# Moving weight loads, weight preparation, the column list and the input checks to other points of the GNN kernel's schedule

A Trainium2 kernel in Tile, reviewed for correctness before it was run.

## The reference

~~~python
import numpy as np
import jax
import jax.numpy as jnp
def _softmax(x, axis=-1):
    return jax.nn.softmax(x, axis=axis)
def _gelu(x):
    return jax.nn.gelu(x, approximate=True)
def _silu(x):
    return jax.nn.silu(x)
def _sigmoid(x):
    return jax.nn.sigmoid(x)
def _layernorm(x, axis=-1, eps=1e-05):
    m = jnp.mean(x, axis=axis, keepdims=True)
    v = jnp.var(x, axis=axis, keepdims=True)
    return (x - m) / jnp.sqrt(v + eps)
def _scatter_add(tgt, idx, src, axis=0):
    return tgt.at[idx].add(src)
def _segment_sum(src, seg, n):
    return jax.ops.segment_sum(src, seg, n)
kernel_name = 'mk_gnn_resnorm_d1_gnn_r8_f4eb6c'
def setup_inputs(seed: int=0):
    np.random.seed(seed)
    _w = jnp.asarray
    def _rec_inputs():
        import jax
        import jax.numpy as jnp
        _gk = jax.random.key(seed)
        x = -0.0005121 + 1.001 * jax.random.normal(jax.random.fold_in(_gk, 1), (12500, 64), jnp.float32)
        src = jax.random.randint(jax.random.fold_in(_gk, 2), (200000,), 0, 12500, jnp.int32)
        dst = jnp.minimum((12500 * jax.random.uniform(jax.random.fold_in(_gk, 3), (200000,)) ** 2.0).astype(jnp.int32), 99999)
        _o = jnp.argsort(dst, stable=True)
        src = src[_o]
        dst = dst[_o]
        edge_attr_32 = 0.000216709 + 1.00012 * jax.random.normal(jax.random.fold_in(_gk, 12), (200000, 32), jnp.float32)
        return (x, src, dst, edge_attr_32)
    x, src, dst, edge_attr_32 = _rec_inputs()
    def _L0_gnn_setup():
        import jax, jax.numpy as jnp
        import numpy as np
        N_NODES = 6250
        N_EDGES = 100000
        D_NODE = 64
        D_EDGE = 32
        D_HID = 128
        def _mlp(x, W1, b1, W2, b2):
            return jax.nn.relu(x @ W1 + b1) @ W2 + b2
        key = jax.random.key(seed)
        ks = jax.random.split(key, 12)
        inp = {'nodes': jax.random.normal(ks[0], (N_NODES, D_NODE), dtype=jnp.float32), 'row': jax.random.randint(ks[1], (N_EDGES,), 0, N_NODES, dtype=jnp.int32), 'col': jax.random.randint(ks[2], (N_EDGES,), 0, N_NODES, dtype=jnp.int32), 'edge_features': jax.random.normal(ks[3], (N_EDGES, D_EDGE), dtype=jnp.float32)}
        d_in_msg = 2 * D_NODE + D_EDGE
        inp['mW1'] = jax.random.normal(ks[4], (d_in_msg, D_HID), dtype=jnp.float32) / np.sqrt(d_in_msg)
        inp['mb1'] = jnp.zeros((D_HID,), dtype=jnp.float32)
        inp['mW2'] = jax.random.normal(ks[5], (D_HID, D_NODE), dtype=jnp.float32) / np.sqrt(D_HID)
        inp['mb2'] = jnp.zeros((D_NODE,), dtype=jnp.float32)
        d_in_upd = 2 * D_NODE
        inp['uW1'] = jax.random.normal(ks[6], (d_in_upd, D_HID), dtype=jnp.float32) / np.sqrt(d_in_upd)
        inp['ub1'] = jnp.zeros((D_HID,), dtype=jnp.float32)
        inp['uW2'] = jax.random.normal(ks[7], (D_HID, D_NODE), dtype=jnp.float32) / np.sqrt(D_HID)
        inp['ub2'] = jnp.zeros((D_NODE,), dtype=jnp.float32)
        return inp
    _L0_gnn_all = _L0_gnn_setup()
    _L0_gnn_in = {k: v for k, v in _L0_gnn_all.items() if k in ('mW1', 'mb1', 'mW2', 'mb2', 'uW1', 'ub1', 'uW2', 'ub2')}
    del _L0_gnn_all
    return {'x': x, 'src': src, 'dst': dst, 'edge_attr_32': edge_attr_32, 'L0_gnn_mW1': _L0_gnn_in['mW1'], 'L0_gnn_mb1': _L0_gnn_in['mb1'], 'L0_gnn_mW2': _L0_gnn_in['mW2'], 'L0_gnn_mb2': _L0_gnn_in['mb2'], 'L0_gnn_uW1': _L0_gnn_in['uW1'], 'L0_gnn_ub1': _L0_gnn_in['ub1'], 'L0_gnn_uW2': _L0_gnn_in['uW2'], 'L0_gnn_ub2': _L0_gnn_in['ub2']}
def reference(x, src, dst, edge_attr_32, L0_gnn_mW1, L0_gnn_mb1, L0_gnn_mW2, L0_gnn_mb2, L0_gnn_uW1, L0_gnn_ub1, L0_gnn_uW2, L0_gnn_ub2):
    import jax
    import jax.numpy as jnp
    def _L0_gnn_ref(nodes, row, col, edge_features, mW1, mb1, mW2, mb2, uW1, ub1, uW2, ub2):
        import jax, jax.numpy as jnp
        import numpy as np
        N_NODES = 6250
        N_EDGES = 100000
        D_NODE = 64
        D_EDGE = 32
        D_HID = 128
        def _mlp(x, W1, b1, W2, b2):
            return jax.nn.relu(x @ W1 + b1) @ W2 + b2
        msg_in = jnp.concatenate([nodes[row], nodes[col], edge_features], axis=-1)
        messages = _mlp(msg_in, mW1, mb1, mW2, mb2)
        aggregated = jax.ops.segment_sum(messages, col, num_segments=nodes.shape[0])
        upd_in = jnp.concatenate([nodes, aggregated], axis=-1)
        return _mlp(upd_in, uW1, ub1, uW2, ub2)
    x = _layernorm(x + _L0_gnn_ref(x, src, dst, edge_attr_32, L0_gnn_mW1, L0_gnn_mb1, L0_gnn_mW2, L0_gnn_mb2, L0_gnn_uW1, L0_gnn_ub1, L0_gnn_uW2, L0_gnn_ub2), axis=-1)
    return x
_drawn_inputs = setup_inputs
def setup_inputs(seed=0):
    import zlib
    import numpy as np
    out = dict(_drawn_inputs(seed))
    spreads = {'L0_gnn_mb1': (0.0, 0.1),
     'L0_gnn_mb2': (0.0, 0.1),
     'L0_gnn_ub1': (0.0, 0.311),
     'L0_gnn_ub2': (0.0, 0.1)}
    factors = {}
    for name, (base, spread) in spreads.items():
        noise = np.random.default_rng([zlib.crc32(name.encode()), seed]).standard_normal(out[name].shape)
        drawn = base * np.exp(spread * noise) if base else spread * noise
        out[name] = jnp.asarray(drawn.astype(out[name].dtype))
    for name, factor in factors.items():
        out[name] = (out[name] * factor).astype(out[name].dtype)
    return out
~~~

## The kernel before

This version passed the check below.

Parts that the change does not touch are left out, as marked.

~~~python
from contextlib import ExitStack
import numpy as np
import concourse.bass as bass
import concourse.tile as tile
from concourse import mybir
from concourse.masks import make_identity
from concourse._compat import with_exitstack
F32 = mybir.dt.float32
I32 = mybir.dt.int32
AF = mybir.ActivationFunctionType
ALU = mybir.AluOpType
AX = mybir.AxisListType
ET = mybir.EngineType
P = 128
N, D, DE, DH = 12500, 64, 32, 128
E = 200000
EPS = 1e-5
NB = -(-N // P)
NPAD = NB * P
NT = -(-E // P)
SUB = 6
SUP = 12
NSUP = -(-NT // SUP)
NTP = NSUP * SUP
EPAD = NTP * P
NSUB = -(-NT // SUB)
WIN = 32
TPP = -(-NTP // P)
EBULK = TPP * P * P
PADDST = -100000
PADWIN = 1000000
EK, SK = (0, P - DE), (DE, DE + WIN)
ROWB = 9
XG = 8
AHEAD, EACH = 8, 4
NCH = 8
HB = NCH // 2
EARLY = NCH * P
GE = 26
BS = 11
ZEROS, ZFIRST = 16, 8
UB = 4
NCOL = (-(-N // P) + UB) * P
UN = 416
UW = 512
WIDE = 3
ONE = D - 1
LS = 8
# ... lines 49 to 54 left out
LISTS = [t for s in range(NSUP * SUP // SUB) for t in (listed(s) + [listed(s)[-1]] * LS)[:LS]]
XCOLS = NB * P
XBASE = 8320
U8 = mybir.dt.uint8
YBASE = XBASE + 4 * XCOLS
LEAD = 8
OFFS = 4
SBASE = (33556480, 33554432)
CBASE = 33566720
PACE = ((3, 0.474), (50, 0.501), (130, 0.479), (170, 0.465), (261, 0))
FINAL = 258
SUMMED = 255
def progress(s):
    return sum(r * max(0, min(s + 1, b) - a) for (a, r), (b, _) in zip(PACE, PACE[1:]))
COPIED = []
# ... lines 70 to 72 left out
LAST = 4 * (N - 1)
CHUNK = 8
# ... lines 75 to 86 left out
UPD = updates()
NODES = 32
SEL = SUP * WIN
ZTOP = 6 * SEL
YC = WIN + NODES * SUP // 2
UL = min(UB * P, -(-int(N * (1 - (UPD[-1] * SUB * P / E) ** 2) + WIN // 2) // 64) * 64)
UV = UN + WIN
assert UL <= UV
@with_exitstack
def gnn_kernel(ctx: ExitStack, tc: tile.TileContext, x1T, x, eT, e_rows, src, src_row, dst, dst_row, wlist, wrow, wnext, whalf,
               mW1, mb1, mW2, mb2, uW1, ub1, uW2, ub2, out):
    nc = tc.nc
    const = ctx.enter_context(tc.tile_pool(name="const", bufs=1))
    dram = ctx.enter_context(tc.tile_pool(name="dram", bufs=1, space=bass.MemoryType.DRAM))
    psum = ctx.enter_context(tc.tile_pool(name="psum", bufs=2, space=bass.MemoryType.PSUM))
    A = dram.tile([NPAD, DH], F32, name="tab_a")
    B = dram.tile([NPAD, DH], F32, name="tab_b")
    B0 = dram.tile([EARLY, DH], F32, name="tab_b0")
    BF = mybir.dt.bfloat16
    K = len(UPD)
    xtop = const.tile([P, XCOLS], F32, name="xtop")
    xbot = const.tile([P, XCOLS], F32, name="xbot")
    src_s = const.tile([P, NT], I32, name="src_s")
    lists = const.tile([P, len(LISTS)], I32, name="lists")
    wint, woff, wcnt = (lists[q:q + 1] for q in (0, 32, 64))
    past = const.tile([1, 1], F32, name="past")
    col_a = const.tile([P, 2, P, 2], I32, name="col_a")
    b1 = const.tile([P, DH], F32, name="b1")
    sums_s = [const.tile([P, UV], F32, name=f"sums_s{k}") for k in range(2)]
    xw = [const.tile([P, UB * P], F32, name=f"xw{k}") for k in range(2)]
    hT = const.tile([DH, UB * P], F32, name="hTu")
    rhs = [const.tile([P, SUP // 2, DH], F32, name=f"rhs{k}") for k in range(2)]
    operand = [const.tile([P, SUP // 2, P], F32, name=f"l{k}") for k in range(3)]
    w2 = const.tile([DH, D], F32, name="w2")
    b2c = const.tile([D, 1], F32, name="b2c")
    u1a = const.tile([D, DH], F32, name="u1a")
    ub1_s = const.tile([DH, 1], F32, name="ub1_s")
    u2 = const.tile([DH, D], F32, name="u2")
    u2c = const.tile([DH, D], F32, name="u2c")
    ux = const.tile([P, D], F32, name="ux")
    w2u = const.tile([DH, DH], F32, name="w2u")
    eps = const.tile([P, 1], F32, name="eps")
    ones = const.tile([P, 1], F32, name="ones")
    slot_i = const.tile([P, WIN], I32, name="slot_i")
    pidx_i = const.tile([P, 1], I32, name="pidx_i")
    pidx = const.tile([P, 1], F32, name="pidx")
    one = const.tile([P, 1], BF, name="one")
    band = const.tile([P, ZTOP + WIN], F32, name="band")
    w1a, w1b, ident, uz = (band[:, ZTOP - (q + 1) * DH:ZTOP - q * DH] for q in range(4))
    zero_b = band[:, ZTOP // 2:ZTOP // 2 + UW // 2].bitcast(BF)
    cpool = ctx.enter_context(tc.tile_pool(name="cpsum", bufs=1, space=bass.MemoryType.PSUM))
    cps = cpool.tile([P, YC + UB * D], F32, name="cps")
    slot = cps[:, :WIN]
    drc = const.tile([P, NT], F32, name="drc")
    flag_i = const.tile([1, 1], I32, name="flag_i")
    usup = const.tile([1, K], I32, name="usup")
    ustep = const.tile([1, K], I32, name="ustep")
    wh = const.tile([P, NTP // 2], I32, name="wh")
    wa = const.tile([SUP, NSUP], I32, name="wa")
    wb = const.tile([SUP, NSUP], I32, name="wb")
    rows = ctx.enter_context(tc.tile_pool(name="rows", bufs=ROWB))
    xg = {}
    def frees(s):
        a = (XG + 1) // 2 + s - XG - ROWB
        return min(2 * a + 1, XG - 1) if a < (XG + 1) // 2 else XG + a - (XG + 1) // 2
    def tiles(s):
        return range(s * SUB, min((s + 1) * SUB, NT))
    def gathered_tiles(s):
        return tiles(s)[:SUB - 2 * (s in COPIED)]
    def gather(s):
        if s >= XG or s % 2 == 0:
            buf = rows.tile([P, SUB, DH], F32, name="xg")
# ... lines 159 to 164 left out
        xg[s] = buf, a
        return [(s, i) for i in range(len(gathered_tiles(s)))]
    def fetch(unit, behind=None):
        s, i = unit
# ... lines 169 to 172 left out
        if behind is not None:
            tc.add_manual_dep(ins.ins, behind.ins.name,
                              mybir.DependencyInfo(mybir.DependencyClass.Sync, mybir.DependencyReason.DATA), reason="pace")
    with tc.tile_pool(name="work", bufs=2) as work, tc.manual_schedule():
        L, S, SB, xs, hs, pcs, sums = {}, {}, {}, {}, {}, {}, {}
        pt = psum.tile([P, SUB // 2, P], F32, name="pt", tag="sums")
# ... lines 179 to 186 left out
        def first_nodes(a, b):
            c = WIN + SUP // 2 * (a % NODES)
            nc.vector.tensor_scalar(cps[:, c:c + SUP // 2 * (b - a)], wh[:, SUP // 2 * a:SUP // 2 * b], pidx, None, op0=ALU.add)
        def select_rows(g):
            l = L[g]
            if g and g % NODES == 0:
                first_nodes(g, min(g + NODES, NSUP))
            c = WIN + SUP // 2 * (g % NODES)
            node = cps[:, c:c + SUP // 2]
# ... lines 196 to 199 left out
        def select(g):
            nt = min(SUP, NT - g * SUP)
            s = band[:, g % 3 * SEL:(g % 3 + 1) * SEL].rearrange("p (k w) -> p k w", w=WIN)
            nc.vector.tensor_tensor(s[:, :nt], slot.unsqueeze(1).broadcast_to([P, nt, WIN]),
                                    drc[:, g * SUP:g * SUP + nt].unsqueeze(2).broadcast_to([P, nt, WIN]),
                                    op=ALU.is_equal)
            S[g] = s
# ... lines 207 to 212 left out
        def whole(at):
            return 4 * -(-len(at) // 4)
        def windows(s):
            g = s // (SUP // SUB)
            n = shared(g)
            r = rhs[g % 2]
            tab, last = (B0, EARLY - WIN) if g < GE else (B, N - 1)
            at = [t for t in listed(s) if t < NT]
            skip = sum(t < s * SUB for t in at)
            if skip == len(at):
                return
            _, ws = nc.values_load_multi_w_load_instructions(
                wint[0:1, s * LS:s * LS + whole(at)], engines=[ET.SP], min_val=0, max_val=last,
# ... lines 226 to 231 left out
                    nc.sync.dma_start(r[SK[0]:SK[1] + WIN, k, :],
                                      tab[bass.ds(w, WIN), :].unsqueeze(0).broadcast_to([2, WIN, DH]))
        def transpose(s):
            a = xg.pop(s)[1]
            xt = sums_s[s % 2][:, :SUB // 2 * P].rearrange("p (k n) -> p k n", n=P)
            for k in range(SUB // 2):
                nc.tensor.transpose(pt[:, k, :], a[:, 2 * k:2 * k + 2].rearrange("p k d -> p (k d)"), ident)
            nc.scalar.copy(xt, pt)
            xs[s] = xt
        def columns_list():
            cols = work.tile([P, 2, 2, P], I32, name="cols", tag="tb", bufs=4)
            for r in range(2):
                n = min(P, NSUB - 1 - LEAD - r * P)
                v = src_row[:, ((LEAD + r * P) * SUB + SUB - 2) * P:]
                nc.sync.dma_start(cols[:n, r].rearrange("k b e -> k (b e)"),
                                  bass.AP(v.tensor, v.offset, [[SUB * P, n], [1, 2 * P]]))
                for b, base in enumerate((XBASE, YBASE)):
                    nc.vector.tensor_scalar(col_a[:n, r, :, b], cols[:n, r, b], 4.0, float(base), op0=ALU.mult, op1=ALU.add)
        x8, y8 = xtop.bitcast(U8), xbot.bitcast(U8)
        def portion(s, own):
            found = []
            for j, c in enumerate(COPIED):
                total = own(j)
                lo, hi = (min(max(int((progress(s + d) - j) * total / CHUNK + 1e-6) * CHUNK, 0), total) for d in (-1, 0))
                if lo < hi:
                    if c not in xc:
                        xc[c] = work.tile([P, P], F32, name="xc", bufs=3)
                    found.append((xc[c], c - LEAD, lo, hi, j))
            return found
        def addresses(k, a, m, engine):
            _, v = nc.values_load_multi_w_load_instructions(
                col_a[k % P:k % P + 1, k // P].rearrange("k e b -> k (e b)")[:, 2 * a:2 * m], engines=[engine], min_val=XBASE,
                max_val=YBASE + LAST, skip_runtime_bounds_check_because="sources are node numbers")
            v = [w.with_bounds(min_val=base, max_val=base + LAST, guaranteed_mod_val=0, out_of_modulus=4)
                 for w, base in zip(v, (XBASE, YBASE) * (m - a))]
            return [(e, x8[:, bass.ds(v[2 * (e - a)] - XBASE, 4)], y8[:, bass.ds(v[2 * (e - a) + 1] - YBASE, 4)])
                    for e in range(a, m)]
        def share(todo, part, of):
            c = CHUNK // 2
            n = max(int(len(todo) / of / c + 0.5), 1) * c
            todo = todo[part * n:(part + 1) * n if part + 1 < of else None]
            while todo:
                o, k, a = todo[0]
                m = min(len([t for t in todo if t[1] == k]), CHUNK // 2)
                todo = todo[m:]
                yield o, k, a, a + 2 * m
# ... lines 278 to 290 left out
        def parts(n):
            return [(slice(b, b + 1), (n - b + 1) // 2) for b in range(2) if n > b]
        def edge_part(s):
            n = len(tiles(s))
            g, j = divmod(s, SUP // SUB)
            pc = psum.tile([P, 2, 4, DH], F32, name="pc")[:, :, :SUB // 2]
            made = []
            for i in range(n):
# ... lines 299 to 302 left out
                ends = s >= SUMMED and i + 2 >= n
                done = nc.tensor.matmul(pc[:, b, k, :], L[g][q:q + 64, m, :], rhs[g % 2][q:q + 64, w, :],
                                 start=k == 0, stop=ends and not copied)
                if copied:
                    done = nc.tensor.matmul(pc[:, b, k, :], xc[s][q:q + 64], w1a[q:q + 64], start=False, stop=ends)
                made.append(done)
            pcs[s] = pc
            return made
        def node_part(s):
            n = len(tiles(s))
            added = None
            pc = pcs.pop(s)
            h = work.tile([P, 2, SUB // 2, DH], F32, name="h")
            if s < XG:
                xt = xs.pop(s)
                for i in range(n):
                    k, b = divmod(i, 2)
                    q = 64 * b
                    nc.tensor.matmul(pc[:, b, k, :], xt[q:q + 64, k, :], w1a[q:q + 64], start=False,
                                     stop=i + 2 >= n)
                nc.scalar.activation(h, pc, AF.Relu)
            else:
                a = xg.pop(s)[0].rearrange("p (b k) f -> p b k f", b=2)
                if s >= SUMMED:
                    added_here(s, n, h, a, pc)
                elif n == SUB:
                    m = SUB // 2 - (s in COPIED)
                    for b in range(2):
                        added = nc.tensor.matmul(pc[:, b, :m], ident, a[:, b, :m], start=False, stop=True)
                    late.append((h, pc))
            hs[s] = h
            return added
        def added_here(s, n, h, a, pc):
            m = SUB // 2 - (s in COPIED)
            blocks = [(slice(0, 2), m)] if n == SUB else parts(n)
            for b, m in blocks:
                nc.vector.tensor_tensor(h[:, b, :m], a[:, b, :m], pc[:, b, :m], op=ALU.add)
            for b, m in blocks:
                if n == SUB:
                    nc.vector.tensor_scalar(h[:, b, :m], h[:, b, :m], 0.0, None, op0=ALU.max)
                else:
                    nc.scalar.activation(h[:, b, :m], h[:, b, :m], AF.Relu)
            if n == SUB and m < SUB // 2:
                nc.vector.tensor_scalar(h[:, :, m:], pc[:, :, m:], 0.0, None, op0=ALU.max)
        late = []
        def positive():
            for h, pc in late:
                nc.vector.tensor_scalar(h, pc, 0.0, None, op0=ALU.max)
            late.clear()
        def opened(u):
            ps = psum.tile([DH, UW], F32, name="sums")
            pn = psum.tile([1, UW], F32, name="cnt", bufs=1)
            nc.tensor.matmul(ps, zero_b[:, :P], zero_b, start=True, stop=False)
            sums[u] = ps, pn
        def places(which, s, at, base):
            _, v = nc.values_load_multi_w_load_instructions(
                which[0:1, s * LS:s * LS + whole(at)], engines=[ET.PE], min_val=base, max_val=base + 4 * UN,
                skip_runtime_bounds_check_because="they are limited to this")
            return [w.with_bounds(min_val=base, max_val=base + 4 * UN, guaranteed_mod_val=0, out_of_modulus=4)
                    for w in v]
        def collect(s):
# ... lines 364 to 366 left out
            u = period[s]
            ends = s == NSUB - 1 or period[s + 1] != u
            if s == 0 or period[s - 1] != u:
                opened(u)
            ps, pn = sums[u]
            h = hs.pop(s)
            at = [t for t in listed(s) if t < NT]
            cs, ws = ([found[at.index(opener(t))] for t in tiles(s)]
                      for found in (places(wcnt, s, at, CBASE), places(woff, s, at, SBASE[u % 2])))
            pn8, ps8 = pn.bitcast(U8), ps.bitcast(U8)
            if s == 0 or period[s - 1] != u:
                nc.tensor.matmul(pn, zero_b[:, 0:1], zero_b, start=True, stop=False)
            for i in range(n):
                nc.tensor.matmul(pn8[:, bass.ds(cs[i] - CBASE, 4 * WIN)].bitcast(F32), one, SB[g][:, k0 + i, :, 1], start=False,
# ... lines 381 to 420 left out
        def from_nodes(u, pu=None):
            n = width(u)
            if pu is None:
                pu = psum.tile([DH, UW], F32, name="sums")[:, :n]
# ... lines 425 to 436 left out
        def squares(u):
            n = blocks(u)
            sq = work.tile([P, UB, D], F32, name="y")
# ... lines 440 to 442 left out
        def statistics(u):
            n = blocks(u)
            ss = work.tile([P, UB], F32, name="ss")
            nc.vector.tensor_reduce(ss[:, :n], sqs.pop(u)[:, :n], AX.X, ALU.add)
            mvs[u] = ss
        def deviation(u):
            n, ss = blocks(u), mvs.pop(u)
            sd = work.tile([P, UB], F32, name="sd")
            nc.scalar.activation(sd[:, :n], ss[:, :n], AF.Sqrt, bias=eps, scale=1.0 / D)
            sds[u] = sd
        def norm(u):
            n, y, sd = blocks(u), ys.pop(u), sds.pop(u)
            rs = work.tile([P, UB], F32, name="rs")
            nc.vector.reciprocal(rs[:, :n], sd[:, :n])
            o = work.tile([P, UB, D], F32, name="y")
# ... lines 458 to 463 left out
        WCH = 512
# ... lines 465 to 477 left out
        def spread(c):
            n = min(NCH, NB - c)
            return [(h, min(HB, n - HB * h)) for h in range(2) if n > HB * h]
        def columns_of(h, a, b, queue):
            m = min(b, NB // NCH)
            if m > a:
                queue.dma_start((yfull if h else xfull)[64 * h:64 * h + 64, a:m, HB * h:HB * h + HB],
# ... lines 485 to 492 left out
        def zeros(i, n, engine):
# ... lines 494 to 497 left out
            else:
                nc.scalar.activation(t, ident[:D, 0:1].broadcast_to([D, w]), AF.Copy, scale=0.0)
        def products(c, w):
            pb = psum.tile([P, 2, HB, DH], F32, name="pb", tag="pc")
            for i in range(HB):
                for h, m in spread(c):
                    if i < m:
                        nc.tensor.matmul(pb[:, h, i, :], (xbot if h else xtop)[64 * h:64 * h + 64, (c + HB * h + i) * P:(c + HB * h + i + 1) * P],
                                         w[64 * h:64 * h + 64], start=True, stop=True)
            return pb, work.tile([P, 2, HB, DH], F32, name="tb", bufs=4)
        def chunk_a(c):
            pb, tb = products(c, w1a)
            for h, m in spread(c):
                if h:
                    nc.vector.tensor_copy(tb[:, h, :m], pb[:, h, :m])
                else:
                    copied = nc.scalar.copy(tb[:, h, :m], pb[:, h, :m])
            n = min(NCH, NB - c)
            nc.sync.dma_start(Av[:, c:c + n, :], tb.rearrange("p h i f -> p (h i) f")[:, :n])
            return copied
        def chunk_b(c, into):
            pb, tb = products(c, w1b)
            n = min(NCH, NB - c)
            pf, tf = (t.rearrange("p h i f -> p (h i) f")[:, :n] for t in (pb, tb))
            nc.vector.tensor_tensor(tf, pf, b1.unsqueeze(1).broadcast_to([P, n, DH]), op=ALU.add)
            for v in into:
                nc.sync.dma_start(v[:, c:c + n, :], tf)
        def offsets():
# ... lines 526 to 529 left out
            while k < K:
                end = UPD[k + 1:] + [NSUB]
                d = end[0] - UPD[k]
                n = 1
# ... lines 534 to 544 left out
            yield
            for v in (woff[:, :NSUB * LS], ustep[:, 1:]):
                nc.vector.tensor_scalar(v, v, 0.0, float(UN), op0=ALU.max, op1=ALU.min)
                yield
            v = woff[:, :NSUB * LS]
            nc.vector.tensor_scalar(wcnt[:, :NSUB * LS], v, 4.0, float(CBASE), op0=ALU.mult, op1=ALU.add)
            yield
            nc.vector.tensor_scalar(v, v, 4.0, float(SBASE[0]), op0=ALU.mult, op1=ALU.add)
            yield
            for k, d, n in runs:
                if k % 2 == 0:
                    k, n = k + 1, n - 1
                if n > 0:
                    o = ov[:, UPD[k]:UPD[k] + n * d].rearrange("o (n d) t -> o n (d t)", n=n)[:, ::2]
                    nc.vector.tensor_scalar(o, o, float(SBASE[1] - SBASE[0]), None, op0=ALU.add)
                    if k % 4 == 0:
                        yield
        dst_s = drc.bitcast(I32)
        nc.scalar.dma_start(src_s[:, :64], src[:, :64])
        columns_of(0, 0, 1, nc.sync)
# ... lines 565 to 567 left out
        for a, b in ((1, 3), (3, 7), (7, 13)):
            columns_of(0, a, b, nc.sync)
            columns_of(1, a, b, nc.scalar)
            if a == 1:
                for h in range(2):
                    nc.sync.dma_start(w1b[64 * h:64 * h + D], mW1[D:2 * D, :])
                nc.scalar.dma_start(b1, mb1.rearrange("(o f) -> o f", o=1).broadcast_to([P, DH]))
        make_identity(nc, ident)
        nc.gpsimd.iota(slot_i, pattern=[[1, WIN]], base=0, channel_multiplier=0)
        nc.gpsimd.iota(pidx_i, pattern=[[0, 1]], base=-SK[0], channel_multiplier=1)
# ... lines 578 to 591 left out
            for r in rhs:
                for o in EK:
                    nc.sync.dma_start(r[o:o + DE], mW1[2 * D:, :].unsqueeze(1).broadcast_to([DE, SUP // 2, DH]))
        todo = list(range(2 * ZEROS))
        for _ in range(ZFIRST):
            zeros(todo.pop(0), ZEROS, nc.vector)
        for _ in range(2):
            zeros(todo.pop(0), ZEROS, nc.scalar)
        places_made = offsets()
        for k, c in enumerate(range(0, NB, NCH)):
            copied = chunk_a(c)
            for i, u in enumerate(first[:EACH]):
                fetch(u, None if i else copied)
            first = first[EACH:]
            for e in (nc.scalar, nc.vector):
                if todo:
                    zeros(todo.pop(0), ZEROS, e)
            if k == 0:
                nc.sync.dma_start(wint, wlist)
# ... lines 611 to 617 left out
            if k == 3:
                nc.vector.tensor_tensor(drc[:, :8 * SUP], dst_s[:, :8 * SUP], early, op=ALU.subtract)
                first_nodes(0, 8)
                w0 = wint[:, :GE * SUP // SUB * LS]
                nc.vector.tensor_scalar(past, w0[:, GE * SUP // SUB * LS - 1:], float(EARLY - WIN), None, op0=ALU.is_gt)
                nc.vector.tensor_scalar(w0, w0, float(EARLY - WIN), None, op0=ALU.min)
                constant_rows()
            if k == 4:
# ... lines 626 to 628 left out
                others((k - 5) * 2, (k - 5) * 2 + 4)
            if k in (5, 6):
                windows(k - 5)
            if k in (5, 7):
                g = (k - 5) // 2
                select_rows(g)
                load(g)
                select(g)
                counts(g)
            if k > 3:
                for _ in range(OFFS):
                    next(places_made, None)
        assert not todo
        for _ in places_made:
            pass
        columns_list()
        assert not first
        def rest(s):
            if s == 6:
                first_nodes(8, NODES)
            for stage, a in ((relative, s - 3), (absolute_load, s - 1)):
                if a in (0, 2, 4):
                    stage(8 * SUP + a // 2 * WCH, min(8 * SUP + (a // 2 + 1) * WCH, NT))
            if s == 2:
                halves(4 * SUP, NTP // 2)
            if s == BS:
                nc.sync.dma_start(wa, wrow.rearrange("o (p c) -> (o p) c", c=NSUP))
                nc.sync.dma_start(wb, wnext.rearrange("o (p c) -> (o p) c", c=NSUP))
                nc.scalar.dma_start(w2, mW2)
                nc.scalar.dma_start(u1a, uW1[D:2 * D, :])
                nc.scalar.dma_start(b2c, mb2.rearrange("(f o) -> f o", o=1))
                nc.vector.memset(uz[:D], 0.0)
                nc.vector.memset(ux[:D], 0.0)
                nc.vector.memset(eps, EPS)
                nc.vector.memset(ones, 1.0)
                nc.vector.tensor_copy(ux[D:], ident[D:, D:])
                nc.scalar.dma_start(uz[D:], uW1[0:D, :])
                nc.scalar.dma_start(ux[ONE:ONE + 1], ub2.rearrange("(o f) -> o f", o=1))
                nc.scalar.dma_start(ub1_s, ub1.rearrange("(f o) -> f o", o=1))
                nc.scalar.dma_start(u2, uW2)
            elif s == BS + 2:
                weights()
                checks()
        def weights():
            pw = psum.tile([D, DH], F32, name="pw", tag="pc")
            nc.tensor.transpose(pw, w2, ident)
            w2T = work.tile([D, DH], F32, name="w2T", bufs=1)
            nc.vector.tensor_copy(w2T, pw)
            pw2 = psum.tile([DH, DH], F32, name="pw2", tag="pc")
            nc.tensor.matmul(pw2, w2T, u1a, start=True, stop=True)
            nc.vector.tensor_copy(w2u, pw2)
            pw3 = psum.tile([1, DH], F32, name="pw3", tag="pc")
            nc.tensor.matmul(pw3, b2c, u1a, start=True, stop=True)
            nc.vector.tensor_copy(uz[0:1, :], pw3)
            for i, (v, w) in enumerate(((u2, u2c), (ux, ux))):
                mean = work.tile([P, 1], F32, name=f"mean{i}", bufs=1)
                nc.vector.tensor_reduce(mean, v, AX.X, ALU.add)
                nc.vector.tensor_scalar(mean, mean, 1.0 / D, None, op0=ALU.mult)
                nc.vector.tensor_scalar(w, v, mean, None, op0=ALU.subtract)
        def checks():
            mm = work.tile([P, 4], F32, name="mm", bufs=1)
            r = E - (NT - 1) * P
            nc.vector.tensor_reduce(mm[:, 0:1], drc, AX.X, ALU.max)
            nc.vector.tensor_reduce(mm[:, 1:2], drc[:, :NT - 1], AX.X, ALU.min)
            nc.vector.tensor_tensor(mm[:r, 1:2], mm[:r, 1:2], drc[:r, NT - 1:], op=ALU.min)
            back = work.tile([SUP, NSUP], F32, name="back", bufs=1)
            nc.vector.tensor_tensor(back, wb, wa, op=ALU.is_lt)
            nc.vector.memset(mm[:, 2:3], 0.0)
            nc.vector.tensor_reduce(mm[:SUP, 2:3], back, AX.X, ALU.add)
            nc.vector.tensor_scalar(mm[:, 0:1], mm[:, 0:1], float(WIN - 1), None, op0=ALU.is_gt)
            nc.vector.tensor_scalar(mm[:, 1:2], mm[:, 1:2], 0.0, None, op0=ALU.is_lt)
            nc.vector.tensor_reduce(mm[:, 3:4], mm[:, 0:3], AX.X, ALU.add)
            pf = psum.tile([1, 1], F32, name="pf", tag="pc")
            nc.tensor.matmul(pf, mm[:, 3:4], ones, start=True, stop=True)
            uf = work.tile([1, K + 1], F32, name="uf", bufs=1)
            nc.vector.tensor_copy(uf[:, :K], usup)
            nc.vector.memset(uf[:, K:], float(N))
            gap = work.tile([1, K + 1], F32, name="gap", bufs=1)
            nc.vector.tensor_tensor(gap[:, :K], uf[:, 1:], uf[:, :-1], op=ALU.subtract)
            nc.vector.tensor_scalar(gap[:, :K - 1], gap[:, :K - 1], float(UN), None, op0=ALU.is_gt)
            nc.vector.tensor_scalar(gap[:, K - 1:K], gap[:, K - 1:K], float(min(UN, UL)), None, op0=ALU.is_gt)
            nc.vector.tensor_copy(gap[:, K:], past)
            bad = work.tile([1, 1], F32, name="bad", bufs=1)
            nc.vector.tensor_reduce(bad, gap, AX.X, ALU.add)
            nc.vector.tensor_tensor(flag_i, pf, bad, op=ALU.add)
        due = {(UPD[u + 1] if u + 1 < K else NSUB) + 1: u for u in range(K)}
        period = [max(u for u in range(K) if UPD[u] <= s) for s in range(NSUB)]
        transpose(0)
        edge_part(0)
        gathered = XG
        chunks = list(range(0, NB, NCH))
        for s in range(FINAL):
            g, j = divmod(s, SUP // SUB)
            units = []
            while gathered < NSUB and frees(gathered) < s and gathered <= s + XG:
                units += gather(gathered)
                gathered += 1
            paced = s > 0 and s + 1 < NSUB and 0 < len(units) <= SUB
            for u in units[:1] if paced else units:
                fetch(u)
            units = units[1:] if paced else []
            def earlier(n):
                return next((u for d, u in due.items() if u + 2 < K and s - d == n and (n < 2 or u + 3 < K)), None)
            windows(s + 2)
            added = node_part(s)
# ... lines 734 to 790 left out
                fetch(u)
            if earlier(4) is not None:
                store(earlier(4))
        assert FINAL == UPD[K - 1] == NSUB - 3 and gathered == NSUB and not units and not late
        windows(FINAL + 2)
        node_part(FINAL)
        collect(FINAL - 1)
        close_counts(K - 2)
        close_sums(K - 2)
        residual(K - 3)
        squares(K - 3)
        columns(K - 1)
        edge_part(FINAL + 1)
        statistics(K - 3)
        deviation(K - 3)
        update(K - 2)
        activated(K - 2)
        node_part(FINAL + 1)
        norm(K - 3)
        store(K - 3)
        collect(FINAL)
        carry(K - 1)
        edge_part(FINAL + 2)
        node_part(FINAL + 2)
        residual(K - 2)
        squares(K - 2)
        statistics(K - 2)
        deviation(K - 2)
        collect(FINAL + 1)
        norm(K - 2)
        store(K - 2)
        collect(FINAL + 2)
        close_counts(K - 1)
        close_sums(K - 1)
        from_nodes(K - 1)
        update(K - 1)
        activated(K - 1)
        residual(K - 1)
        squares(K - 1)
        statistics(K - 1)
        deviation(K - 1)
        norm(K - 1)
        store(K - 1)
    flag = nc.values_load(flag_i[0:1, 0:1], min_val=0, max_val=2 * EBULK,
                          skip_runtime_bounds_check_because="a count of edges")
    with tc.If(flag > 0), tc.tile_pool(name="gen", bufs=1) as up:
        b2 = up.tile([P, D], F32, name="b2")
        nc.sync.dma_start(b2, mb2.rearrange("(o f) -> o f", o=1).broadcast_to([P, D]))
        ub2_s = up.tile([P, D], F32, name="ub2_s")
        nc.sync.dma_start(ub2_s, ub2.rearrange("(o f) -> o f", o=1).broadcast_to([P, D]))
        u1 = up.tile([P, DH], F32, name="u1")
        nc.sync.dma_start(u1[:D], uW1[D:2 * D, :])
        nc.sync.dma_start(u1[D:], uW1[0:D, :])
        agg = dram.tile([NPAD + P, D], F32, name="agg")
        ZCH = 11
        zero = up.tile([P, ZCH * D], F32, name="zero")
# ... lines 847 to 849 left out
        wab = up.tile([P, DH], F32, name="wab")
        nc.sync.dma_start(wab, mW1[:2 * D, :])
        we = up.tile([DE, DH], F32, name="we")
        nc.sync.dma_start(we, mW1[2 * D:, :])
        down_i = up.tile([P, P], I32, name="down_i")
        nc.gpsimd.iota(down_i, pattern=[[-1, P]], base=P, channel_multiplier=0)
        down = up.tile([P, P], F32, name="down")
        nc.vector.tensor_copy(down, down_i)
        part_i = up.tile([P, 1], I32, name="part_i")
        nc.gpsimd.iota(part_i, pattern=[[0, 1]], base=NPAD, channel_multiplier=1)
        spare = up.tile([P, 1], F32, name="spare")
        nc.vector.tensor_copy(spare, part_i)
        first = up.tile([P, 1], F32, name="first")
        nc.vector.tensor_scalar(first, spare, -1.0, float(NPAD + P), op0=ALU.mult, op1=ALU.add)
        with tc.For_i(0, NT, 1) as t:
            ix = up.tile([P, 2], I32, name="ix")
            nc.sync.dma_start(ix[:, 0:1], src[:, bass.ds(t, 1)])
            nc.sync.dma_start(ix[:, 1:2], dst[:, bass.ds(t, 1)])
            di = up.tile([P, P], I32, name="di")
            nc.sync.dma_start(di, dst_row[:, bass.ds(t * P, P)].broadcast_to([P, P]))
            er = up.tile([P, DE], F32, name="er")
            nc.sync.dma_start(er, e_rows[bass.ds(t * P, P), :])
            real = up.tile([P, 1], F32, name="real")
            nc.vector.tensor_scalar(real, ix[:, 1:2], 0.0, None, op0=ALU.is_ge)
            safe = up.tile([P, 1], F32, name="safe")
            nc.vector.tensor_scalar(safe, ix[:, 1:2], 0.0, None, op0=ALU.max)
            di2 = up.tile([P, 1], I32, name="di2")
            nc.vector.tensor_copy(di2, safe)
            rows = up.tile([P, 2, D], F32, name="rows")
# ... lines 879 to 881 left out
            px = psum.tile([P, P], F32, name="px", tag="sums")
            nc.tensor.transpose(px, rows.rearrange("p k d -> p (k d)"), ident)
            xx = up.tile([P, P], F32, name="xx")
            nc.vector.tensor_copy(xx, px)
            pe = psum.tile([DE, P], F32, name="pe", tag="sums")
            nc.tensor.transpose(pe, er, ident)
            ee = up.tile([DE, P], F32, name="ee")
            nc.vector.tensor_copy(ee, pe)
            pc = psum.tile([P, DH], F32, name="pcg", tag="pc")
            nc.tensor.matmul(pc, xx, wab, start=True, stop=False)
            nc.tensor.matmul(pc, ee, we, start=False, stop=True)
            hb = up.tile([P, DH], F32, name="hb")
            nc.vector.tensor_tensor(hb, pc, b1, op=ALU.add)
            h = up.tile([P, DH], F32, name="hg")
            nc.scalar.activation(h, hb, AF.Relu)
            sel = up.tile([P, P], F32, name="selg")
            nc.vector.tensor_tensor(sel, di, ix[:, 1:2].broadcast_to([P, P]), op=ALU.is_equal)
            wd = up.tile([P, P], F32, name="wd")
            nc.vector.tensor_tensor(wd, sel, down, op=ALU.mult)
            m = up.tile([P, 1], F32, name="m")
            nc.vector.tensor_reduce(m, wd, AX.X, ALU.max)
            lead = up.tile([P, 1], F32, name="lead")
            nc.vector.tensor_tensor(lead, m, first, op=ALU.is_equal)
            nc.vector.tensor_tensor(lead, lead, real, op=ALU.mult)
            row = up.tile([P, 1], F32, name="row")
            nc.vector.tensor_tensor(row, safe, spare, op=ALU.subtract)
            nc.vector.tensor_tensor(row, row, lead, op=ALU.mult)
            io = up.tile([P, 1], I32, name="io")
            nc.vector.tensor_tensor(io, row, spare, op=ALU.add)
            ph = psum.tile([P, P], F32, name="phg", tag="cnt", bufs=1)
            nc.tensor.matmul(ph, h, sel, start=True, stop=True)
            mT = up.tile([P, P], F32, name="mT")
            nc.scalar.copy(mT, ph)
            po = psum.tile([P, D], F32, name="po", tag="sums")
            nc.tensor.matmul(po, sel, b2, start=True, stop=False)
            nc.tensor.matmul(po, mT, w2, start=False, stop=True)
            msg = up.tile([P, D], F32, name="msg")
            nc.vector.tensor_copy(msg, po)
            nc.gpsimd.indirect_dma_start(
                out=agg[:, :], out_offset=bass.IndirectOffsetOnAxis(ap=io[:, 0:1], axis=0),
                in_=msg, in_offset=None, compute_op=ALU.add)
        with tc.For_i(0, NB, 1) as c:
            ax = up.tile([P, 2, D], F32, name="ax")
            nc.sync.dma_start(ax[:, 0, :], agg[bass.ds(c * P, P), :])
            nc.sync.dma_start(ax[:, 1, :], x[bass.ds(c * P, P), :])
            pa = psum.tile([P, P], F32, name="pa", tag="sums")
            nc.tensor.transpose(pa, ax.rearrange("p k d -> p (k d)"), ident)
            aT = up.tile([P, P], F32, name="aT")
            nc.vector.tensor_copy(aT, pa)
            ph = psum.tile([DH, P], F32, name="phu", tag="pc")
            nc.tensor.matmul(ph, u1, aT, start=True, stop=True)
            hT = up.tile([DH, P], F32, name="hT")
            nc.scalar.activation(hT, ph, AF.Relu, bias=ub1_s)
            pu = psum.tile([P, D], F32, name="pug", tag="sums")
            nc.tensor.matmul(pu, hT, u2, start=True, stop=True)
            y = up.tile([P, D], F32, name="y")
            nc.vector.tensor_tensor(y, ax[:, 1], pu, op=ALU.add)
            nc.vector.tensor_tensor(y, y, ub2_s, op=ALU.add)
            st = up.tile([P, nc.vector.BN_STATS_DIM], F32, name="st")
            nc.vector.bn_stats(out=st, in_=y)
            mv = up.tile([P, nc.vector.BN_AGGR_DIM], F32, name="mv")
            nc.vector.bn_aggr(out=mv, in_=st)
            sd = up.tile([P, 1], F32, name="sd")
            nc.scalar.activation(sd, mv[:, 1:2], AF.Sqrt, bias=eps)
            rs = up.tile([P, 1], F32, name="rs")
            nc.vector.reciprocal(rs, sd)
            o = up.tile([P, D], F32, name="o")
            nc.vector.tensor_scalar(o, y, mv[:, 0:1], rs, op0=ALU.subtract, op1=ALU.mult)
            nc.sync.dma_start(out[bass.ds(c * P, P), :], o)
def kernel(x, src, dst, edge_attr_32, L0_gnn_mW1, L0_gnn_mb1, L0_gnn_mW2, L0_gnn_mb2,
# ... lines 952 to 985 left out
    args = [nc.dram_tensor(k, v.shape, mybir.dt.from_np(v.dtype), kind="ExternalInput").ap()
            for k, v in arrays.items()]
    args.append(nc.dram_tensor("out_0", (NCOL, D), F32, kind="ExternalOutput").ap())
# ... lines 989 to 993 left out
~~~

## The change

The change evens out work over the hand-ordered schedule. The small weight DMAs are issued one per chunk while table A is built, so the derived weights can be made at step 1 instead of step 13. The column list is fetched at chunk 8 and converted at chunk 11, so its DMA latency is hidden. The checks that choose the general path are split: the cheap node checks stay at step 13, while the two long reductions over `drc` and the final flag move into gaps of the tail.

~~~diff
--- before.py
+++ after.py
@@ -237,15 +237,19 @@
             for k in range(SUB // 2):
                 nc.tensor.transpose(pt[:, k, :], a[:, 2 * k:2 * k + 2].rearrange("p k d -> p (k d)"), ident)
             nc.scalar.copy(xt, pt)
             xs[s] = xt
-        def columns_list():
+        def columns_asked():
             cols = work.tile([P, 2, 2, P], I32, name="cols", tag="tb", bufs=4)
             for r in range(2):
                 n = min(P, NSUB - 1 - LEAD - r * P)
                 v = src_row[:, ((LEAD + r * P) * SUB + SUB - 2) * P:]
                 nc.sync.dma_start(cols[:n, r].rearrange("k b e -> k (b e)"),
                                   bass.AP(v.tensor, v.offset, [[SUB * P, n], [1, 2 * P]]))
+            return cols
+        def columns_list(cols):
+            for r in range(2):
+                n = min(P, NSUB - 1 - LEAD - r * P)
                 for b, base in enumerate((XBASE, YBASE)):
                     nc.vector.tensor_scalar(col_a[:n, r, :, b], cols[:n, r, b], 4.0, float(base), op0=ALU.mult, op1=ALU.add)
         x8, y8 = xtop.bitcast(U8), xbot.bitcast(U8)
         def portion(s, own):
@@ -597,8 +601,11 @@
             zeros(todo.pop(0), ZEROS, nc.vector)
         for _ in range(2):
             zeros(todo.pop(0), ZEROS, nc.scalar)
         places_made = offsets()
+        weight_loads = {2: (w2, mW2), 3: (u1a, uW1[D:2 * D, :]), 4: (b2c, mb2.rearrange("(f o) -> f o", o=1)),
+                        5: (uz[D:], uW1[0:D, :]), 6: (ux[ONE:ONE + 1], ub2.rearrange("(o f) -> o f", o=1)),
+                        7: (ub1_s, ub1.rearrange("(f o) -> f o", o=1)), 8: (u2, uW2)}
         for k, c in enumerate(range(0, NB, NCH)):
             copied = chunk_a(c)
             for i, u in enumerate(first[:EACH]):
                 fetch(u, None if i else copied)
@@ -634,15 +641,27 @@
                 select_rows(g)
                 load(g)
                 select(g)
                 counts(g)
+            if k == 1:
+                nc.vector.memset(uz[:D], 0.0)
+                nc.vector.memset(ux[:D], 0.0)
+                nc.vector.memset(eps, EPS)
+                nc.vector.memset(ones, 1.0)
+                nc.vector.tensor_copy(ux[D:], ident[D:, D:])
+            if k in weight_loads:
+                o, i = weight_loads[k]
+                nc.scalar.dma_start(o, i)
+            if k == 8:
+                cols = columns_asked()
+            if k == 11:
+                columns_list(cols)
             if k > 3:
                 for _ in range(OFFS):
                     next(places_made, None)
         assert not todo
         for _ in places_made:
             pass
-        columns_list()
         assert not first
         def rest(s):
             if s == 6:
                 first_nodes(8, NODES)
@@ -653,23 +672,12 @@
                 halves(4 * SUP, NTP // 2)
             if s == BS:
                 nc.sync.dma_start(wa, wrow.rearrange("o (p c) -> (o p) c", c=NSUP))
                 nc.sync.dma_start(wb, wnext.rearrange("o (p c) -> (o p) c", c=NSUP))
-                nc.scalar.dma_start(w2, mW2)
-                nc.scalar.dma_start(u1a, uW1[D:2 * D, :])
-                nc.scalar.dma_start(b2c, mb2.rearrange("(f o) -> f o", o=1))
-                nc.vector.memset(uz[:D], 0.0)
-                nc.vector.memset(ux[:D], 0.0)
-                nc.vector.memset(eps, EPS)
-                nc.vector.memset(ones, 1.0)
-                nc.vector.tensor_copy(ux[D:], ident[D:, D:])
-                nc.scalar.dma_start(uz[D:], uW1[0:D, :])
-                nc.scalar.dma_start(ux[ONE:ONE + 1], ub2.rearrange("(o f) -> o f", o=1))
-                nc.scalar.dma_start(ub1_s, ub1.rearrange("(f o) -> f o", o=1))
-                nc.scalar.dma_start(u2, uW2)
+            elif s == 1:
+                weights()
             elif s == BS + 2:
-                weights()
-                checks()
+                nodes_checked()
         def weights():
             pw = psum.tile([D, DH], F32, name="pw", tag="pc")
             nc.tensor.transpose(pw, w2, ident)
             w2T = work.tile([D, DH], F32, name="w2T", bufs=1)
@@ -684,33 +692,36 @@
                 mean = work.tile([P, 1], F32, name=f"mean{i}", bufs=1)
                 nc.vector.tensor_reduce(mean, v, AX.X, ALU.add)
                 nc.vector.tensor_scalar(mean, mean, 1.0 / D, None, op0=ALU.mult)
                 nc.vector.tensor_scalar(w, v, mean, None, op0=ALU.subtract)
-        def checks():
-            mm = work.tile([P, 4], F32, name="mm", bufs=1)
-            r = E - (NT - 1) * P
-            nc.vector.tensor_reduce(mm[:, 0:1], drc, AX.X, ALU.max)
-            nc.vector.tensor_reduce(mm[:, 1:2], drc[:, :NT - 1], AX.X, ALU.min)
-            nc.vector.tensor_tensor(mm[:r, 1:2], mm[:r, 1:2], drc[:r, NT - 1:], op=ALU.min)
+        mm = work.tile([P, 4], F32, name="mm", bufs=1)
+        bad = work.tile([1, 1], F32, name="bad", bufs=1)
+        def nodes_checked():
             back = work.tile([SUP, NSUP], F32, name="back", bufs=1)
             nc.vector.tensor_tensor(back, wb, wa, op=ALU.is_lt)
             nc.vector.memset(mm[:, 2:3], 0.0)
             nc.vector.tensor_reduce(mm[:SUP, 2:3], back, AX.X, ALU.add)
-            nc.vector.tensor_scalar(mm[:, 0:1], mm[:, 0:1], float(WIN - 1), None, op0=ALU.is_gt)
-            nc.vector.tensor_scalar(mm[:, 1:2], mm[:, 1:2], 0.0, None, op0=ALU.is_lt)
-            nc.vector.tensor_reduce(mm[:, 3:4], mm[:, 0:3], AX.X, ALU.add)
-            pf = psum.tile([1, 1], F32, name="pf", tag="pc")
-            nc.tensor.matmul(pf, mm[:, 3:4], ones, start=True, stop=True)
             uf = work.tile([1, K + 1], F32, name="uf", bufs=1)
             nc.vector.tensor_copy(uf[:, :K], usup)
             nc.vector.memset(uf[:, K:], float(N))
             gap = work.tile([1, K + 1], F32, name="gap", bufs=1)
             nc.vector.tensor_tensor(gap[:, :K], uf[:, 1:], uf[:, :-1], op=ALU.subtract)
             nc.vector.tensor_scalar(gap[:, :K - 1], gap[:, :K - 1], float(UN), None, op0=ALU.is_gt)
             nc.vector.tensor_scalar(gap[:, K - 1:K], gap[:, K - 1:K], float(min(UN, UL)), None, op0=ALU.is_gt)
             nc.vector.tensor_copy(gap[:, K:], past)
-            bad = work.tile([1, 1], F32, name="bad", bufs=1)
             nc.vector.tensor_reduce(bad, gap, AX.X, ALU.add)
+        def largest():
+            nc.vector.tensor_reduce(mm[:, 0:1], drc, AX.X, ALU.max)
+        def smallest():
+            nc.vector.tensor_reduce(mm[:, 1:2], drc[:, :NT - 1], AX.X, ALU.min)
+        def flagged():
+            r = E - (NT - 1) * P
+            nc.vector.tensor_tensor(mm[:r, 1:2], mm[:r, 1:2], drc[:r, NT - 1:], op=ALU.min)
+            nc.vector.tensor_scalar(mm[:, 0:1], mm[:, 0:1], float(WIN - 1), None, op0=ALU.is_gt)
+            nc.vector.tensor_scalar(mm[:, 1:2], mm[:, 1:2], 0.0, None, op0=ALU.is_lt)
+            nc.vector.tensor_reduce(mm[:, 3:4], mm[:, 0:3], AX.X, ALU.add)
+            pf = psum.tile([1, 1], F32, name="pf", tag="pc")
+            nc.tensor.matmul(pf, mm[:, 3:4], ones, start=True, stop=True)
             nc.vector.tensor_tensor(flag_i, pf, bad, op=ALU.add)
         due = {(UPD[u + 1] if u + 1 < K else NSUB) + 1: u for u in range(K)}
         period = [max(u for u in range(K) if UPD[u] <= s) for s in range(NSUB)]
         transpose(0)
@@ -796,8 +807,9 @@
         node_part(FINAL)
         collect(FINAL - 1)
         close_counts(K - 2)
         close_sums(K - 2)
+        largest()
         residual(K - 3)
         squares(K - 3)
         columns(K - 1)
         edge_part(FINAL + 1)
@@ -806,8 +818,9 @@
         update(K - 2)
         activated(K - 2)
         node_part(FINAL + 1)
         norm(K - 3)
+        smallest()
         store(K - 3)
         collect(FINAL)
         carry(K - 1)
         edge_part(FINAL + 2)
@@ -823,8 +836,9 @@
         close_counts(K - 1)
         close_sums(K - 1)
         from_nodes(K - 1)
         update(K - 1)
+        flagged()
         activated(K - 1)
         residual(K - 1)
         squares(K - 1)
         statistics(K - 1)
~~~

## The check

The check is the build for the chip, then a run in the instruction-level simulator with its race detector on. The run must end, and the outputs must be finite and agree with the reference within bounds. The ways it can end:

A. it passes
B. a data race: two accesses to the same memory (SBUF, PSUM or DRAM) that nothing orders, a PSUM bank conflict among them
C. a semaphore race: a wait that different increments can meet, or an increment or clear that is not ordered with a wait and can change what the wait sees
D. deadlock or hang: instructions wait on each other for ever, whether the build finds the cycle, the simulator stops, or the run times out
E. NaN or inf turns up in an output or on the way
F. wrong values: finite, but they differ from the reference by more than the check allows
G. a read of memory that was never written or still holds another tile's data, or an access out of bounds
H. the build refuses the kernel: no space, an operand or instruction that the hardware rules do not allow, or a check of the builder such as low-precision accumulation
I. the chip stops the program with an error

## The review, before the run

**`cols` in tag "tb" (least trusted).** It has `bufs=4`, is first written at k == 8 and last read by `columns_list(cols)` at k == 11.
- NB = 98 and NCH = 8 give 13 chunks, k = 0..12, so both branches run and `cols` is bound before use.
- Each `chunk_a` takes one "tb" tile at the top of its trip. Between the write and the last read those are k = 9, 10 and 11: three tiles plus `cols` fill four slots exactly. The k = 12 tile comes after the read in program order.
- Even strict rotation therefore gives no cycle. Slots taken from a free pool leave more room.
- `chunk_b` also takes "tb". The fresh `chunks` list before the step loop, and the `EARLY` table of one chunk, suggest that only chunk 0 runs in this loop. Its call is in left-out lines. An extra tile would matter only under strict rotation.
- Rows read are `[:n]`, n = 128 and 124, the same as those loaded.

**`uz` inside `band`.** ZTOP = 2304, so `uz` is columns 1792..1919.
- `select` uses 0..1151, `zero_b` 1152..1407, `ident` 1920..2047, `w1b` 2048..2175 and `w1a` 2176..2303. Nothing shown overlaps.
- The memset now runs at k == 1 and the DMA of `uz[D:]` at k == 5. A left-out temporary placed in `uz` before step 11 would now be overwritten; `early` is the only candidate. No shown line puts it there.

**`ux`.** The memset of `ux[:D]` and the copy from `ident` come at k == 1, the DMA of row `ONE` at k == 6, and the in-place mean subtraction in `weights()`. The write order is the old one, and Tile orders the overlaps.

**`weights()` at step 1.** `w2`, `u1a`, `b2c`, `uz`, `ux` and `u2` are all issued by k == 8, before the step loop. `rest(1)` is called, because `absolute_load` already depends on s − 1 = 0.
- `pw`, `pw2` and `pw3` share tag "pc", two slots of two banks. For s < XG, `node_part` reads its `pc` immediately by `activation(h, pc, AF.Relu)`, so at most the next step's `pc` is live. The same call fitted at step 13, where `late` could hold a tile longer.
- Written-bits: the next `edge_part` starts each bank with `start=k == 0` over 128 partitions, which clears what `pw` set.

**Split checks.** `mm` and `bad` have their own tags with `bufs=1`, so a long life blocks nobody.
- Column 2 of `mm` is written at step 13, column 0 by `largest`, column 1 by `smallest`. `flagged` then reads 0:3, so every byte has been written on all 128 partitions.
- `drc` is complete by step 7: 96 + 3·512 covers NT = 1563. It stays in use by `select`, and no shown line writes it later, so a late reduction gives the early result.
- The last-tile handling, r = 64, is unchanged.
- `wa` and `wb` are still loaded at step 11, before `nodes_checked` at 13. `past` and `usup` were already read at that step.

**`flagged()` in the tail.** `pf` takes a "pc" slot after `node_part(FINAL + 2)` has read the last `pc`. `from_nodes` takes its accumulator from "sums". `flag_i` is written before the block closes and before `nc.values_load(flag_i...)`.

**Hard-coded bases.** `SBASE` and `CBASE` match "sums" and "cnt", whose allocation order is unchanged. `XBASE` concerns the const pool, also unchanged. The expressions subtract the base from a register that includes it, so the offset is relative to the tile either way.

**Space.** No new tags or sizes appear. PSUM stays at 4 + 2 + 1 + 1 = 8 banks.

**Names.** `o, i = weight_loads[k]` rebinds outer names only after the trip's use of `i`. The visible nested functions bind their own.

**Numerics.** The arithmetic is identical; only the time of issue moves.

Chances: A 86, B 2, C 1, D 3, E 1, F 3, G 2, H 2, I 0.
Forecast: A

## The result

The version passed the check. It also gave the right result on a Trainium2 chip.

## Which parts matter

Each of these was run through the same check:

- the change without its part at lines 601 to 638 (from `for k, c in enumerate(range(0, NB, NCH)):`) of the kernel before: was refused by the build ("  line 987, in kernel: with tile.TileContext(nc) as tc:")

## Why

The change alters when instructions are issued, not what they compute. It holds because, in the lines shown, each moved write still precedes its readers in code order, and no tile outlives its slot count.

**Sole writers.** The step-11 block lost its loads of `w2`, `u1a`, `b2c`, `uz[D:]`, `ux[ONE:ONE + 1]`, `ub1_s` and `u2`, and its fills of `uz`, `ux`, `eps` and `ones`. In the lines shown, those now come only from the chunk loop. The loop also makes the only calls of `columns_asked` and `columns_list`. The run with that part left out was refused by the build, and the text printed points only at `with tile.TileContext(nc) as tc:`. This fits tiles with readers and no writer, but the printed line gives no reason. It shows that the part is needed; it does not test its placing.

**`cols`.** NB = 98 in steps of 8 gives trips 0 to 12, so trips 8 and 11 exist. After `cols = columns_asked()` the `chunk_a` calls of trips 9, 10 and 11 each take a "tb" tile. With `cols` that makes four against `bufs=4`. Trip 12 claims its tile after `columns_list(cols)` in code order. One trip later, the claim of trip 12 would come before that read. Under strict rotation it would need a slot freed only by a later instruction (not run).

**Order of fills.** `nc.vector.memset(ux[:D], 0.0)` stands at trip 1 and the load of row `ONE` = 63 at trip 6. With the two swapped, Tile would keep that order and the memset would erase `ub2`, giving wrong values (not run). `uz[0:1, :]` is likewise written by `weights()` after the memset at trip 1.

**`uz` in `band`.** `uz` is columns 1792 to 1919. The selection tiles end at 1151, `zero_b` at 1407, and `ident` begins at 1920. Filling it early therefore touches none of them.

**`weights()` at step 1.** The seven loads are issued by trip 8, before the step loop; `weights()` reads five of them (`w2`, `u1a`, `b2c`, the `ub2` row of `ux`, and `u2`). `pw`, `pw2` and `pw3` share the two "pc" slots with `edge_part`. For `s < XG`, `node_part` reads its `pc` at once with `nc.scalar.activation(h, pc, AF.Relu)`. The later matmuls shown in those slots open their banks with `start=True` or `start=k == 0`, which clears the written bits.

**Split checks.** `mm` and `bad` have tags of their own with `bufs=1`, so their longer lives block nobody. Columns 2, 0 and 1 of `mm` are written, in that order, before `flagged` reads `mm[:, 0:3]`. `drc` is complete by step 7 and no shown line writes it later. Calling `flagged()` before `smallest()` would have read column 1 unwritten (not run). `flag_i` is written inside the scheduled block, before `nc.values_load(flag_i[0:1, 0:1]`.

**Not settled.** The runs do not show which way `tc.If(flag > 0)` went, and no run with inputs made to raise the flag is shown. Whether `chunk_b` adds "tb" tiles between trips 8 and 11 lies in left-out lines.

## On a chip

The version gave the right result on a Trainium2 chip, so that question is answered for the run made. One thing that a simulator pass alone may leave open is PSUM state: the Trainium skill's page "PSUM — Partial Sum Buffer" says that written-bits and data persist from earlier kernels. In the code, the matmul groups shown in "pc" open with `start=True` or `start=k == 0`, so they do not depend on that state; the transpose into `pw` shows no start flag in its call.

## The review in hindsight

The forecast was right. The deciding step was the slot count for `cols`: "three tiles plus `cols` fill four slots exactly", with the tile of trip 12 claimed after the read in program order. The second was the check that the loads of `w2`, `u1a`, `b2c`, `uz`, `ux` and `u2` are issued by trip 8, ahead of `weights()` at step 1; the seventh load, `ub1_s`, is not named there, and `weights()` does not read it. The run with the loop part left out supports treating that part as essential.

One gap is real. The review confirmed that `flag_i` is written before it is read. It did not say that the general path behind `tc.If(flag > 0)` also computes `out`, so a wrongly raised flag might still end in right values. It also did not follow that path's readers of the moved tiles `w2`, `u2`, `ub1_s` and `eps`. All four are written before it by the same loads and memset, so the forecast does not change.

## What to carry to other kernels

When loads move away from their old place, list every tile the removed block wrote and find its new writer ahead of the first reader; the run without the new loop part was refused by the build. When a tile of a shared tag is fetched early and read late, count the tiles of that tag that are live at the same time against `bufs`. When a check that chooses between two paths is split, confirm that each piece is written before the final reduction, and note that a pass need not show which path ran.
